# Cross-attention with a side context, then a quantised FFN, per batch

A Trainium2 kernel in raw Bass, and a series of changes to it. Each change is traced through the code, then its result is given.

The kernel runs 16 batches through four overlapped stages: in step t each engine works on L = t+2, A = t+1, Bt = t and C = t-1. SP moves data, Pool does normalisation arithmetic and segment sums, ACT copies and evaluates Ln, Exp and Square, the vector engine does statistics and reductions, and PE does matmuls and transposes into eight PSUM banks. `run` peels the first and last steps, where stages out of range are `None`, and puts the middle ones two per pass in a `Fori`. Many buffers have two slots chosen by batch parity. Between engines, order comes only from semaphores: `Signal.of` turns a batch and a position k into a count, a register expression inside the loop, and `back(n)` names the batch whose use of a buffer must be over.

## The inputs

The reference program's inputs, by name, type and shape:

~~~text
x: float32 [16, 128, 512]
ctx_1024: float32 [16, 128, 256]
L0_xattn_Wq: float32 [512, 512]
L0_xattn_bq: float32 [512]
L0_xattn_Wk: float32 [256, 512]
L0_xattn_bk: float32 [512]
L0_xattn_Wv: float32 [256, 512]
L0_xattn_bv: float32 [512]
L0_xattn_Wkv_dca: float32 [256, 1024]
L0_xattn_bkv_dca: float32 [1024]
L0_xattn_qn_w: float32 [32]
L0_xattn_qn_b: float32 [32]
L0_xattn_kn_w: float32 [32]
L0_xattn_kn_b: float32 [32]
L0_xattn_kn_dca_w: float32 [32]
L0_xattn_kn_dca_b: float32 [32]
L0_xattn_Wo: float32 [512, 512]
L0_xattn_bo: float32 [512]
L0_ffn_kernel: float32 [512, 512]
L0_ffn_bias: float32 [512]
~~~

## The kernel

This version passes the check below. Parts that the changes do not touch are left out, as marked.

~~~python
from contextlib import ExitStack
import numpy as np
import concourse.bass as bass
from concourse import mybir
FP32 = mybir.dt.float32
FP32R = mybir.dt.float32r
FP16 = mybir.dt.float16
BF16 = mybir.dt.bfloat16
I32 = mybir.dt.int32
ALU = mybir.AluOpType
ACT = mybir.ActivationFunctionType
AX = mybir.AxisListType
class Batch:
    def __init__(self, const, reg=None):
        self.const, self.reg = const, reg
        self.parity = const % 2
    def back(self, n):
        return Batch(self.const - n, self.reg)
    def has(self, n):
        return self.reg is not None or self.const >= n
    def index(self):
        return self.const if self.reg is None else self.reg * 2 + self.const
    def scaled(self, n, k):
        if self.reg is None:
            return n * self.const + k
        return self.reg * (2 * n) + (n * self.const + k)
class Signal:
    def __init__(self, sem, per_batch=1, step=1):
        self.sem, self.n, self.step = sem, per_batch, step
    def of(self, batch, k=None):
        k = self.n if k is None else k
        return self.sem, batch.scaled(self.n * self.step, k * self.step)
class ParitySignal:
    def __init__(self, sems):
        self.sems = sems
    def sem(self, batch):
        return self.sems[batch.parity]
    def of(self, batch):
        return self.sems[batch.parity], batch.scaled(8, 16 - 8 * batch.parity)
def xattn_ffn(nc, x, ctx, Wq, bq, Wk, bk, Wv, bv, Wkv_dca, bkv_dca, qn_w, qn_b, kn_w, kn_b,
              kn_dca_w, kn_dca_b, Wo, bo, ffn_kernel, ffn_bias, out, dca_scratch):
    B, T, D = x.shape
    CD = ctx.shape[2]
    DCA = 16
    MAIN = ctx.shape[1] - DCA
    H = 16
    HD = D // H
    P = 128
    XC, YC = D // P, CD // P
    G = 4
    HG = H // G
    VW = 2 * HD + 2
    SCALE = float(HD) ** -0.5
    LN_EPS, HEAD_EPS = 1e-5, 1e-6
    QMAX = 127.0
    TINY = 1e-30
    ROUND = 1.5 * 2.0 ** 23
    EXPONENT = 0x7F800000
    with ExitStack() as stack:
        def sb(name, shape, dt=FP32):
            return stack.enter_context(nc.sbuf_tensor(name, shape, dt))
        def signal(name, per_batch=1, step=1):
            return Signal(stack.enter_context(nc.semaphore(name)), per_batch, step)
        def parity_signal(name):
            return ParitySignal([stack.enter_context(nc.semaphore(f"{name}{p}")) for p in range(2)])
        bank = [stack.enter_context(nc.psum_tensor(f"bank{i}", [P, 512], FP32)) for i in range(8)]
# ... lines 67 to 121 left out
        probs = bias_rows[:, 0:2].rearrange("p a (h n) -> p a h n", n=P)
        k_raw = sb("k_raw", [P, 2, D])
        v_aug = sb("v_aug", [P, 2, H, VW])
        qk_ss, qk_small = sb("qk_ss", [P, 2, H]), sb("qk_small", [P, 6, 2, H])
# ... lines 126 to 129 left out
        neg_max = sb("neg_max", [P, H, 2])
        max_parts = sb("max_parts", [P, P], BF16)
        maxT = sb("maxT", [P, P], BF16)
        rden = sb("rden", [P, 2, HG, 2])
        seg_out = sb("seg_out", [P, 2, HG, 2, HD])
        cT_hi, cT_lo = sb("cT_hi", [P, XC, P], FP32R), sb("cT_lo", [P, XC, P], FP32R)
        f_stat, f_mv, f_small = sb("f_stat", [P, 6]), sb("f_mv", [P, 2]), sb("f_small", [P, 16])
        f_int = sb("f_int", [P, D], BF16)
        f_intT = sb("f_intT", [P, XC, P], BF16)
        spare = sb("spare", [P, 2])
        carrier = [(spare[0:1, i:i + 1], minus_round[0:1], minus_round[0:1]) for i in range(2)]
        dca_in, wd_in, wkv_in, wq_in, wo_in = (signal(n) for n in ("dca_in", "wd_in", "wkv_in", "wq_in", "wo_in"))
        biases_in, norms_in, bv_in = signal("biases_in"), signal("norms_in"), signal("bv_in")
        ffn_in, dca_stored = signal("ffn_in"), signal("dca_stored")
        pool_steps, dve_steps = signal("pool_steps"), signal("dve_steps")
        idents_made, tiles_made, sel_made = signal("idents_made"), signal("tiles_made"), signal("sel_made")
        ydcaT_ready, ydcaT_copied = signal("ydcaT_ready"), signal("ydcaT_copied")
        wd_centred, wkv_centred, wq_centred = signal("wd_centred"), signal("wkv_centred"), signal("wq_centred")
        kvdca_ready, kvdca_copied = signal("kvdca_ready"), signal("kvdca_copied")
        whi_ready, wlo_ready = signal("whi_ready"), signal("wlo_ready")
# ... lines 150 to 153 left out
        x_loaded, y_loaded = parity_signal("x_loaded"), parity_signal("y_loaded")
        kdca_loaded, vdca_loaded = parity_signal("kdca_loaded"), parity_signal("vdca_loaded")
        ln1_steps = signal("ln1_steps", 8)
        ln1_ln, ln1_exp = signal("ln1_ln"), signal("ln1_exp")
        xn_ready, xplus_ready = signal("xn_ready"), signal("xplus_ready")
# ... lines 159 to 185 left out
        attn_ready, x1_ready = signal("attn_ready"), signal("x1_ready")
        ln2_steps = signal("ln2_steps", 11)
        ln2_ln, ln2_exp = signal("ln2_ln"), signal("ln2_exp")
        fcent_ready, frnd_ready, fint_ready = signal("fcent_ready"), signal("frnd_ready"), signal("fint_ready")
# ... lines 190 to 192 left out
        yrnd_ready, u_ready, result_ready = signal("yrnd_ready"), signal("u_ready"), signal("result_ready")
        stored = signal("stored", 1, 16)
        block = stack.enter_context(nc.Block())
        def stages(t, reg=None):
            found = []
            for ahead in (2, 1, 0, -1):
                c = t + ahead
                found.append(Batch(c, reg) if reg is not None or 0 <= c < B else None)
            return found
        def carry_waits(engine, batch):
            if batch.reg is not None:
                engine.tensor_tensor(*carrier[engine is nc.gpsimd], ALU.add)
        def run(engine, step):
            first, last = 2, B - 3
            for t in range(-2, first):
                step(*stages(t))
            pairs = (last - first + 1) // 2
            with engine.Fori(0, pairs) as j:
                step(*stages(first, j))
                step(*stages(first + 1, j))
            for t in range(first + 2 * pairs, B + 1):
                step(*stages(t))
        @block.sync
        def _(sp):
            def load(into, dst, src):
                sp.dma_start(dst, src).then_inc(into.sem, 16)
            def row(v, n=P):
                return v.rearrange("(a n) -> a n", a=1).to_broadcast([n, v.shape[0]])
            def heads(w, half):
                return w.rearrange("p (h s d) -> p h s d", h=H // 2, s=2)[:, :, half, :]
            for j in range(2):
                for i in range(8):
                    load(dca_in, y_dca[DCA * i:DCA * (i + 1), j], ctx[8 * j + i, MAIN:, :])
            load(wd_in, wd_raw[:].rearrange("p c s n -> p c (s n)"), Wkv_dca.rearrange("(c p) n -> p c n", p=P))
            for i in range(2):
                sp.dma_start(x_in[:, i], x[i]).then_inc(x_loaded.sems[i], 16)
                sp.dma_start(y_in[:, i], ctx[i]).then_inc(y_loaded.sems[i], 16)
            load(biases_in, bias_rows[:, 0], row(bq))
            for n, b in enumerate((bk, bv)):
# ... lines 232 to 253 left out
                         src[:, HG * c:HG * (c + 1), 1, :])
            load(bv_in, bv_rows[4:8, :], bkv_dca[D:2 * D].rearrange("(c n) -> c n", n=P))
            load(bv_in, bo_row[:], row(bo))
            load(ffn_in, fk_raw[:], ffn_kernel.rearrange("(c p) n -> p c n", p=P))
            load(ffn_in, fb_row[:], row(ffn_bias))
            sp.wait_ge(kvdca_copied.sem, 4)
            sp.dma_start(dca_scratch.rearrange("(j p) s n -> p j (s n)", p=P),
                         kv_dca[:].rearrange("p j s n -> p j (s n)")).then_inc(dca_stored.sem, 16)
            sp.wait_ge(dca_stored.sem, 16)
            dca_rows = dca_scratch.rearrange("(b r) s n -> b r s n", r=DCA)
            def step(L, A, Bt, C):
                if L is not None and L.has(2):
                    prev = L.back(2)
                    sp.wait_ge(*xn_ready.of(prev))
                    sp.wait_ge(*xplus_ready.of(prev))
                    sp.dma_start(x_in[:, L.parity], x[L.index()]).then_inc(x_loaded.sem(L), 16)
                    sp.wait_ge(*yT_ready.of(prev))
                    sp.dma_start(y_in[:, L.parity], ctx[L.index()]).then_inc(y_loaded.sem(L), 16)
                if A is not None:
                    p = A.parity
                    if A.has(2):
                        sp.wait_ge(*kt_ready.of(A.back(2)))
                        sp.wait_ge(*ksq_ready.of(A.back(2)))
                    sp.dma_start(k_raw[MAIN:P, p], dca_rows[A.index(), :, 0]).then_inc(kdca_loaded.sem(A), 16)
                    if A.has(2):
                        sp.wait_ge(*pv_ready.of(A.back(2)))
                    sp.dma_start(v_aug[MAIN:P, p, :, HD:2 * HD],
                                 dca_rows[A.index(), :, 1].rearrange("p (h d) -> p h d", d=HD)
                                 ).then_inc(vdca_loaded.sem(A), 16)
                if C is not None:
                    sp.wait_ge(*result_ready.of(C))
                    sp.dma_start(out[C.index()], result).then_inc(stored.sem, 16)
            sp.wait_ge(tiles_made.sem, 5)
            run(sp, step)
            sp.wait_ge(stored.sem, 16 * B)
        @block.gpsimd
        def _(pool):
            g = nc.gpsimd
            idents = (ident, ident16, identb)
            for t in idents:
                g.memset(t[:], 0.0).then_inc(pool_steps.sem, 1)
            pool.wait_ge(pool_steps.sem, 3)
            for t in idents:
                g.affine_select(out=t[:], in_=t[:], compare_op=ALU.not_equal, fill=1.0, base=0,
                                pattern=[[-1, P]], channel_multiplier=1).then_inc(idents_made.sem, 1)
            g.memset(v_aug[:], 0.0).then_inc(pool_steps.sem, 1)
            g.memset(ones3[:], 0.0).then_inc(pool_steps.sem, 1)
            g.memset(sel[:], 0.0).then_inc(pool_steps.sem, 1)
            pool.wait_ge(pool_steps.sem, 6)
            g.memset(v_aug[:, :, :, 2 * HD + 1:VW], 1.0).then_inc(pool_steps.sem, 1)
            pool.wait_ge(pool_steps.sem, 7)
            g.memset(v_aug[0:MAIN, :, :, 2 * HD + 1:VW], 0.0).then_inc(tiles_made.sem, 1)
            g.memset(v_aug[0:MAIN, :, :, 2 * HD:2 * HD + 1], 1.0).then_inc(tiles_made.sem, 1)
            g.memset(ones3[0:3, :], 1.0).then_inc(tiles_made.sem, 1)
            g.memset(minus_round[:], -ROUND).then_inc(tiles_made.sem, 1)
            g.memset(max_parts[:], 0.0).then_inc(tiles_made.sem, 1)
            for n, r0 in enumerate((0, 32)):
                pool.wait_ge(tiles_made.sem, 5)
                if n:
                    pool.wait_ge(sel_made.sem, 2)
                for seg, lo, hi in ((0, 0, MAIN), (1, MAIN, P)):
                    part = sel[:, :, lo:hi]
                    g.affine_select(out=part, in_=part, compare_op=ALU.not_equal, fill=1.0, base=-seg - r0,
                                    pattern=[[-2, H], [0, hi - lo]], channel_multiplier=1).then_inc(sel_made.sem, 1)
            pool.wait_ge(fabs_ready.sem, 1)
            g.partition_all_reduce(fk_scale[:], fk_abs[:, 3], P, bass.bass_isa.ReduceOp.max).then_inc(fmax_ready.sem, 1)
            pool.wait_ge(gains_ready.sem, 4)
            pool.wait_ge(out_bias_ready.sem, 1)
            pool.wait_ge(ffn_quantised.sem, 2)
            pool.wait_ge(wlo_ready.sem, 4)
            pool.wait_ge(dca_stored.sem, 16)
            def step(L, A, Bt, C):
                if C is not None:
                    pool.wait_ge(*ln2_steps.of(C, 3))
                    if C.has(1):
                        pool.wait_ge(*frnd_ready.of(C.back(1)))
                    carry_waits(g, C)
                    g.tensor_scalar(f_cent, x1[:, C.parity], f_small[:, 0:1], 1.0, ALU.add, ALU.mult
                                    ).then_inc(fcent_ready.sem, 1)
                if C is not None:
                    pool.wait_ge(*ln2_steps.of(C, 10))
                    if C.has(1):
                        pool.wait_ge(*fint_ready.of(C.back(1)))
                    carry_waits(g, C)
                    g.tensor_scalar(f_rnd, f_cent, f_small[:, 8:9], ROUND, ALU.mult, ALU.add
                                    ).then_inc(frnd_ready.sem, 1)
                def affine(which, tile_t, tile_w, tile_n, gain, shift, t_ready, w_ready, hi_used, lo_used, n_ready):
                    pool.wait_ge(*t_ready.of(A))
                    g.tensor_tensor(tile_w, tile_t, gain[:], ALU.mult).then_inc(w_ready.sem, 1)
                    pool.wait_ge(*w_ready.of(A))
                    if A.has(1):
                        pool.wait_ge(*hi_used.of(A.back(1)))
                        pool.wait_ge(*lo_used.of(A.back(1)))
                    g.tensor_tensor(tile_n, tile_w, shift[:], ALU.add).then_inc(n_ready.sem, 1)
                def combine(gr):
                    pool.wait_ge(*seg_ready.of(Bt, gr + 1))
                    if Bt.has(1):
                        pool.wait_ge(*cT_ready.of(Bt.back(1)))
                    g.tensor_tensor(ctx_out[:, HG * gr:HG * (gr + 1)], seg_out[:, gr % 2, :, 0], seg_out[:, gr % 2, :, 1],
                                    ALU.add).then_inc(ctx_ready.sem, 1)
                if Bt is not None:
                    combine(0)
                if A is not None:
                    affine("k", k_t, k_w, k_n, k_gain, k_shift, kt_ready, kw_ready, khi_ready, klo_ready, kn_ready)
                if Bt is not None:
                    combine(1)
                if L is not None:
                    p = L.parity
                    pool.wait_ge(*ln1_steps.of(L, 8))
                    if L.has(2):
                        pool.wait_ge(*xT_ready.of(L.back(2)))
                    carry_waits(g, L)
                    g.tensor_scalar(x_norm[:, p], x_in[:, p], x_small[:, 0:1], x_small[:, 5:6], ALU.add, ALU.mult
                                    ).then_inc(xn_ready.sem, 1)
                if Bt is not None:
                    combine(2)
                    combine(3)
                if A is not None:
                    affine("q", q_t, q_w, q_n, q_gain, q_shift, qt_ready, qw_ready, qhi_ready, qlo_ready, qn_ready)
                if C is not None:
                    pool.wait_ge(*z_ready.of(C))
                    if C.has(1):
                        pool.wait_ge(*yrnd_ready.of(C.back(1)))
                    g.tensor_tensor(f_y, f_z, fb_row[:], ALU.add).then_inc(y_ready.sem, 1)
                if L is not None:
                    p = L.parity
                    if L.has(2):
                        pool.wait_ge(*x1_ready.of(L.back(2)))
                    g.tensor_tensor(x_plus[:, p], x_in[:, p], out_bias[:], ALU.add).then_inc(xplus_ready.sem, 1)
                if C is not None:
                    pool.wait_ge(*yscale_steps.of(C))
                    if C.has(1):
                        pool.wait_ge(*u_ready.of(C.back(1)))
                    carry_waits(g, C)
                    g.tensor_scalar(f_yr, f_y, f_small[:, 13:14], ROUND, ALU.mult, ALU.add
                                    ).then_inc(yrnd_ready.sem, 1)
            run(pool, step)
        @block.scalar
        def _(act):
            s = nc.scalar
            def copy(dst, src):
                return s.activation(dst, src, ACT.Copy)
            s.preload_act_table_set("natural_log_exp_and_others")
            act.wait_ge(ydcaT_ready.sem, 1)
            copy(y_dcaT[:].rearrange("p j c n -> p (j c n)"), bank[0][:, :]).then_inc(ydcaT_copied.sem, 1)
            for j in range(2):
                act.wait_ge(kvdca_ready.sem, j + 1)
                copy(kv_dca[:, j, 1], bank[3 + 2 * j][:, :]).then_inc(kvdca_copied.sem, 1)
            act.wait_ge(wkv_centred.sem, 2)
            copy(wk_hi[:], wkv_raw[:, :, 0]).then_inc(whi_ready.sem, 1)
            copy(wv_hi[:], wkv_raw[:, :, 1]).then_inc(whi_ready.sem, 1)
            act.wait_ge(wq_centred.sem, XC)
# ... lines 406 to 408 left out
            act.wait_ge(gains_ready.sem, 4)
            act.wait_ge(tiles_made.sem, 5)
            act.wait_ge(bias_split_ready.sem, 2)
            act.wait_ge(wlo_ready.sem, 4)
            act.wait_ge(outb_ready.sem, 1)
            act.wait_ge(dca_stored.sem, 16)
            def step(L, A, Bt, C):
                def rsqrt(small, ln_at, exp_at, src, sig_in, ln_sig, exp_sig, batch, k):
                    act.wait_ge(*sig_in.of(batch, k))
                    s.activation(ln_at, src, ACT.Ln).then_inc(ln_sig.sem, 1)
                    act.wait_ge(*ln_sig.of(batch))
                    s.activation(exp_at, ln_at, ACT.Exp, scale=-0.5).then_inc(exp_sig.sem, 1)
                if C is not None:
                    rsqrt(f_small, f_small[:, 2:3], f_small[:, 3:4], f_small[:, 1:2], ln2_steps, ln2_ln, ln2_exp, C, 4)
                if A is not None:
                    act.wait_ge(*yT_ready.of(A))
                    if A.has(1):
                        act.wait_ge(*v_ready.of(A.back(1)))
                    copy(yT_hi[:].rearrange("p c n -> p (c n)"), bank[1][:, 0:CD]).then_inc(yhi_ready.sem, 1)
                    act.wait_ge(*xT_ready.of(A))
                    if A.has(1):
                        act.wait_ge(*q_ready.of(A.back(1)))
                    copy(xT_hi[:].rearrange("p c n -> p (c n)"), bank[0][:, :]).then_inc(xhi_ready.sem, 1)
                if A is not None:
                    act.wait_ge(*k_ready.of(A))
                    if A.has(2):
                        act.wait_ge(*kt_ready.of(A.back(2)))
                    copy(k_raw[0:MAIN, A.parity], bank[3][0:MAIN, :]).then_inc(kraw_ready.sem, 1)
                if Bt is not None:
                    act.wait_ge(*maxP_ready.of(Bt))
                    if Bt.has(1):
                        act.wait_ge(*shifted_ready.of(Bt.back(1)))
                    copy(maxT[:], bank[7][:, :].bitcast(BF16)[:, 0:P]).then_inc(maxT_ready.sem, 1)
                if A is not None:
                    act.wait_ge(*kraw_ready.of(A))
                    act.wait_ge(*kdca_loaded.of(A))
                    if A.has(1):
                        act.wait_ge(*kss_ready.of(A.back(1)))
                    s.activation(k_sq, k_raw[:, A.parity], ACT.Square).then_inc(ksq_ready.sem, 1)
                if L is not None:
                    rsqrt(x_small, x_small[:, 2:3], x_small[:, 3:4], x_small[:, 1:2], ln1_steps, ln1_ln, ln1_exp, L, 4)
                def expo(gr):
                    act.wait_ge(*shifted_ready.of(Bt, gr + 1))
                    if gr >= 2:
                        act.wait_ge(*pv_ready.of(Bt, gr - 1))
                    elif Bt.has(1):
                        act.wait_ge(*pv_ready.of(Bt.back(1), gr + 3))
                    s.activation(probs[:, gr % 2].rearrange("p h n -> p (h n)"), bank[4 + gr % 2][:, :], ACT.Exp,
                                 scale=exp_scale[:, 0:1]).then_inc(probs_ready.sem, 1)
                if Bt is not None:
# ... lines 459 to 467 left out
                if C is not None:
                    act.wait_ge(*frnd_ready.of(C))
                    if C.has(1):
                        act.wait_ge(*fT_ready.of(C.back(1)))
                    s.activation(f_int[:], f_rnd, ACT.Identity, bias=minus_round[:, 0:1]).then_inc(fint_ready.sem, 1)
                if A is not None:
                    act.wait_ge(*head_steps.of(A, 1))
# ... lines 475 to 479 left out
                if A is not None:
# ... lines 481 to 483 left out
                    copy(v_aug[0:MAIN, A.parity, :, 0:HD],
                         bank[3][0:MAIN, :].rearrange("p (h d) -> p h d", d=HD)).then_inc(vaug_ready.sem, 1)
                if C is not None:
                    act.wait_ge(*fT_ready.of(C))
# ... lines 488 to 511 left out
                if C is not None:
                    act.wait_ge(*yrnd_ready.of(C))
                    if C.has(1):
                        act.wait_ge(*result_ready.of(C.back(1)))
                    s.activation(f_u, f_yr, ACT.Relu, bias=minus_round[:, 0:1]).then_inc(u_ready.sem, 1)
                if A is not None:
                    act.wait_ge(*qstackT_ready.of(A, 2))
# ... lines 519 to 522 left out
        def _(dve):
            v = nc.vector
            count = [0]
            def link(ins):
                count[0] += 1
                ins.then_inc(dve_steps.sem, 1)
                dve.wait_ge(dve_steps.sem, count[0])
            def grouped(ap):
                return ap.rearrange("p (h d) -> p h d", d=HD)
            def wide(ap):
                return ap.unsqueeze(2).to_broadcast([P, ap.shape[1], HD])
            def centre(w, at, done=None):
                link(v.tensor_reduce(head_mean[:, at], grouped(w), AX.X, ALU.add))
                link(v.tensor_scalar(head_mean[:, at], head_mean[:, at], 1.0 / HD, None, ALU.mult))
                last = v.tensor_tensor(grouped(w), grouped(w), wide(head_mean[:, at]), ALU.subtract)
                if done is None:
                    link(last)
                else:
                    last.then_inc(done.sem, 1)
# ... lines 542 to 557 left out
            for c in range(XC):
                centre(wq_raw[:, c], c, wq_centred)
            dve.wait_ge(idents_made.sem, 3)
            for n in range(2):
                rest = bias_rows[:, n]
# ... lines 563 to 597 left out
            dve.wait_ge(outb_ready.sem, 1)
            v.tensor_tensor(out_bias[:], bank[7][:, :], bo_row[:], ALU.add).then_inc(out_bias_ready.sem, 1)
            dve.wait_ge(ffn_in.sem, 32)
            link(v.tensor_scalar(fk_abs.bitcast(I32), fk_raw[:].bitcast(I32), 0x7FFFFFFF, None, ALU.bitwise_and))
# ... lines 602 to 618 left out
            v.tensor_scalar(fk_int[:], fk_raw[:], ROUND, None, ALU.subtract).then_inc(ffn_quantised.sem, 1)
            def chain(batch, steps, k, ins):
                ins.then_inc(steps.sem, 1)
                dve.wait_ge(*steps.of(batch, k))
            def refine(batch, steps, k, var, guess, tmp1, tmp2, root):
                chain(batch, steps, k, v.scalar_tensor_tensor(tmp1, guess, -0.5, var, ALU.mult, ALU.mult))
                chain(batch, steps, k + 1, v.tensor_tensor(tmp2, tmp1, guess, ALU.mult))
                chain(batch, steps, k + 2, v.scalar_tensor_tensor(root, tmp2, 1.5, guess, ALU.add, ALU.mult))
            def step(L, A, Bt, C):
                def maxima(gr):
                    dve.wait_ge(*scores_ready.of(Bt, gr + 1))
                    if Bt.has(1):
                        dve.wait_ge(*maxlo_ready.of(Bt.back(1)))
                    s4 = bank[4 + gr % 2][:, :].rearrange("p (h n) -> p h n", n=P)
                    for seg, lo, hi in ((0, 0, MAIN), (1, MAIN, P)):
                        v.tensor_reduce(neg_max[:, HG * gr:HG * (gr + 1), seg], s4[:, :, lo:hi], AX.X, ALU.max,
                                        negate=True).then_inc(max_ready.sem, 1)
                def normalise(gr):
                    dve.wait_ge(*pv_ready.of(Bt, gr + 1))
                    pv = bank[6 + gr % 2][:, 0:HG * VW].rearrange("p (h n) -> p h n", n=VW)
                    v.reciprocal(rden[:, gr % 2], pv[:, :, 2 * HD:VW]).then_inc(rden_ready.sem, 1)
                    dve.wait_ge(*rden_ready.of(Bt, gr + 1))
                    if gr >= 2:
                        dve.wait_ge(*ctx_ready.of(Bt, gr - 1))
                    elif Bt.has(1):
                        dve.wait_ge(*ctx_ready.of(Bt.back(1), gr + 3))
                    v.tensor_tensor(seg_out[:, gr % 2], pv[:, :, 0:2 * HD].rearrange("p h (s d) -> p h s d", d=HD),
                                    rden[:, gr % 2].unsqueeze(3).to_broadcast([P, HG, 2, HD]), ALU.mult
                                    ).then_inc(seg_ready.sem, 1)
                if C is not None:
                    p = C.parity
                    dve.wait_ge(*x1_ready.of(C))
                    if C.has(1):
                        dve.wait_ge(*result_ready.of(C.back(1)))
                    v.bn_stats(f_stat[:], x1[:, p]).then_inc(ln2_steps.sem, 1)
                    dve.wait_ge(*ln2_steps.of(C, 1))
                    carry_waits(v, C)
                    chain(C, ln2_steps, 2, v.bn_aggr(f_mv[:], f_stat[:]))
                    v.tensor_scalar(f_small[:, 0:1], f_mv[:, 0:1], -1.0, None, ALU.mult).then_inc(ln2_steps.sem, 1)
                    v.tensor_scalar(f_small[:, 1:2], f_mv[:, 1:2], LN_EPS, None, ALU.add).then_inc(ln2_steps.sem, 1)
                if Bt is not None:
                    maxima(0)
                    maxima(1)
                if A is not None:
                    dve.wait_ge(*yhi_ready.of(A))
                    if A.has(1):
# ... lines 665 to 686 left out
                if C is not None:
# ... lines 688 to 691 left out
                    chain(C, ln2_steps, 8, v.tensor_reduce(f_small[:, 7:8], f_cent, AX.X, ALU.max,
                                                           apply_absolute_value=True))
                    chain(C, ln2_steps, 9, v.tensor_scalar(f_small[:, 9:10], f_small[:, 7:8], TINY, 1.0 / QMAX,
                                                           ALU.max, ALU.mult))
                    v.reciprocal(f_small[:, 8:9], f_small[:, 9:10]).then_inc(ln2_steps.sem, 1)
                    v.tensor_tensor(f_small[:, 10:11], f_small[:, 9:10], f_small[:, 6:7], ALU.mult
                                    ).then_inc(ln2_steps.sem, 1)
                if A is not None:
                    p = A.parity
                    dve.wait_ge(*ksq_ready.of(A))
                    if A.has(1):
                        dve.wait_ge(*head_steps.of(A.back(1), 1))
                    v.tensor_reduce(qk_ss[:, 1], grouped(k_sq), AX.X, ALU.add).then_inc(kss_ready.sem, 1)
                if L is not None:
                    p = L.parity
                    dve.wait_ge(*x_loaded.of(L))
                    if L.has(1):
                        dve.wait_ge(*xn_ready.of(L.back(1)))
                    v.bn_stats(x_stat[:], x_in[:, p]).then_inc(ln1_steps.sem, 1)
                    dve.wait_ge(*ln1_steps.of(L, 1))
                    carry_waits(v, L)
                    chain(L, ln1_steps, 2, v.bn_aggr(x_mv[:], x_stat[:]))
                    v.tensor_scalar(x_small[:, 0:1], x_mv[:, 0:1], -1.0, None, ALU.mult).then_inc(ln1_steps.sem, 1)
                    v.tensor_scalar(x_small[:, 1:2], x_mv[:, 1:2], LN_EPS, None, ALU.add).then_inc(ln1_steps.sem, 1)
                if A is not None:
                    dve.wait_ge(*qsq_ready.of(A))
                    v.tensor_reduce(qk_ss[:, 0], grouped(q_sq), AX.X, ALU.add).then_inc(qss_ready.sem, 1)
                    dve.wait_ge(*qss_ready.of(A))
                    dve.wait_ge(*kss_ready.of(A))
                    if A.has(1):
                        dve.wait_ge(*qt_ready.of(A.back(1)))
                        dve.wait_ge(*kt_ready.of(A.back(1)))
                    chain(A, head_steps, 1, v.tensor_scalar(qk_small[:, 0], qk_ss[:], 1.0 / HD, HEAD_EPS,
                                                            ALU.mult, ALU.add))
                if Bt is not None:
                    normalise(0)
# ... lines 728 to 742 left out
                if L is not None:
                    dve.wait_ge(*ln1_exp.of(L))
                    refine(L, ln1_steps, 5, x_small[:, 1:2], x_small[:, 3:4], x_small[:, 4:5], x_small[:, 6:7],
                           x_small[:, 5:6])
                    v.tensor_scalar(x_small[:, 7:8], x_small[:, 5:6], 1.0, None, ALU.mult).then_inc(ln1_steps.sem, 1)
                if Bt is not None:
                    normalise(2)
                    normalise(3)
                def low_and_double(n_ready_hi, parts, src, lo_at, dup_dst, dup_src, lo_sig, parts_sig):
                    dve.wait_ge(*n_ready_hi.of(A))
                    v.tensor_tensor(parts[:, :, lo_at], grouped(src), parts[:, :, 0], ALU.subtract
                                    ).then_inc(lo_sig.sem, 1)
                    dve.wait_ge(*lo_sig.of(A))
                    v.tensor_copy(dup_dst, dup_src).then_inc(parts_sig.sem, 1)
                def stack_half0(bk, T_ready, dst, done, used):
                    dve.wait_ge(*T_ready.of(A, 1))
                    if A.has(2):
                        dve.wait_ge(*shifted_ready.of(A.back(2)))
                    v.tensor_copy(dst[:, A.parity, 0:8].rearrange("p h n -> p (h n)"), bank[bk][:, :].bitcast(FP16)
                                  ).then_inc(done.sem, 1)
                if A is not None:
                    low_and_double(khi_ready, k_parts, k_n, 1, k_parts[:, :, 2:4], k_parts[:, :, 0:2],
                                   klo_ready, kparts_ready)
                if C is not None:
                    dve.wait_ge(*ffn_ready.of(C))
                    dve.wait_ge(*ln2_steps.of(C))
                    if C.has(1):
                        dve.wait_ge(*y_ready.of(C.back(1)))
                    v.scalar_tensor_tensor(f_z, bank[0][:, :], f_small[:, 10:11], fk_scale[:], ALU.mult, ALU.mult
                                           ).then_inc(z_ready.sem, 1)
                if Bt is not None:
                    dve.wait_ge(*chi_ready.of(Bt))
                    if Bt.has(1):
                        dve.wait_ge(*attn_ready.of(Bt.back(1)))
                    v.tensor_tensor(cT_lo[:].rearrange("p c n -> p (c n)"), bank[6][:, :],
# ... lines 778 to 806 left out
        def _(pe):
            mm, tr = nc.tensor.matmul, nc.tensor.transpose
            def split_product(dst, xT_h, xT_l, w_h, w_l, chunks, bias, m):
                first = True
                if bias is not None:
                    mm(dst, ones3[:, 0:m], bias, start=True, stop=False)
                    first = False
                for c in range(chunks):
                    for a, w in ((xT_h, w_h), (xT_h, w_l), (xT_l, w_h)):
                        last = mm(dst, a[:, c, 0:m], w[:, c, :], start=first,
                                  stop=c == chunks - 1 and a is xT_l)
                        first = False
                return last
            pe.wait_ge(idents_made.sem, 3)
            pe.wait_ge(dca_in.sem, 16 * 16)
            for j in range(2):
# ... lines 823 to 839 left out
            last.then_inc(outb_ready.sem, 1)
            pe.wait_ge(tiles_made.sem, 5)
            pe.wait_ge(wlo_ready.sem, 4)
            pe.wait_ge(bias_split_ready.sem, 2)
# ... lines 844 to 846 left out
            pe.wait_ge(ffn_quantised.sem, 2)
            def step(L, A, Bt, C):
                if Bt is not None:
                    p = Bt.parity
# ... lines 851 to 864 left out
                if A is not None:
# ... lines 866 to 871 left out
                    last.then_inc(yT_ready.sem, 1)
                    pe.wait_ge(*xn_ready.of(A))
                    if A.has(1):
                        pe.wait_ge(*qstack1_ready.of(A.back(1)))
                    for c in range(XC):
                        last = tr(bank[0][:, P * c:P * (c + 1)], x_norm[:, p, P * c:P * (c + 1)], ident[:])
                    last.then_inc(xT_ready.sem, 1)
                    pe.wait_ge(*yhi_ready.of(A))
                    pe.wait_ge(*ylo_ready.of(A))
# ... lines 881 to 884 left out
                def shifted(gr):
                    if gr >= 2:
                        pe.wait_ge(*probs_ready.of(Bt, gr - 1))
                    for h in range(HG):
                        hh = HG * gr + h
                        at = bank[4 + gr % 2][:, P * h:P * (h + 1)]
                        mm(at, k_stack[:, Bt.parity, hh], q_stack[:, Bt.parity, hh], start=True, stop=False)
                        last = mm(at, sel[:, hh], maxT[:], start=False, stop=True)
                    last.then_inc(shifted_ready.sem, 1)
# ... lines 894 to 950 left out
                def stacks(parts, half, bk, T_ready):
                    for h in range(8):
                        last = tr(bank[bk][:, :].bitcast(FP16)[:, P * h:P * (h + 1)],
                                  parts[:, 8 * half + h].rearrange("p s d -> p (s d)"), ident16[:])
                    last.then_inc(T_ready.sem, 1)
# ... lines 956 to 981 left out
_INS = ["x", "ctx_1024", "L0_xattn_Wq", "L0_xattn_bq", "L0_xattn_Wk", "L0_xattn_bk", "L0_xattn_Wv", "L0_xattn_bv",
        "L0_xattn_Wkv_dca", "L0_xattn_bkv_dca", "L0_xattn_qn_w", "L0_xattn_qn_b", "L0_xattn_kn_w", "L0_xattn_kn_b",
        "L0_xattn_kn_dca_w", "L0_xattn_kn_dca_b", "L0_xattn_Wo", "L0_xattn_bo", "L0_ffn_kernel", "L0_ffn_bias"]
def kernel(**inputs):
# ... lines 986 to 989 left out
    for name in _INS:
        a = np.ascontiguousarray(inputs[name])
        arrays[f"in_{name}"] = a
        args.append(nc.dram_tensor(f"in_{name}", a.shape, mybir.dt.from_np(a.dtype), kind="ExternalInput").ap())
    shape = tuple(arrays["in_x"].shape)
    out = nc.dram_tensor("out_0", shape, FP32, kind="ExternalOutput").ap()
    scratch = nc.dram_tensor("dca_scratch", (256, 2, shape[2]), FP32, kind="Internal").ap()
# ... lines 997 to 1000 left out
~~~

## The check

Each version is built for the chip and then run in the instruction-level simulator with its race detector on. The run must end, and the outputs must be finite and agree with the reference within bounds. A version can fail by a data race (a PSUM bank conflict among them), a semaphore race, a deadlock, NaN or inf, wrong values, a read of memory that it has not written, or a refusal by the build. The simulator fills memory that was never written with NaN and refuses most reads of bytes that still belong to an earlier tile.

## Change 1, to the kernel above

This one passes the check and is taken as given; a later change starts from it.

~~~diff
--- before.py
+++ after.py
@@ -136,8 +136,6 @@
         f_stat, f_mv, f_small = sb("f_stat", [P, 6]), sb("f_mv", [P, 2]), sb("f_small", [P, 16])
         f_int = sb("f_int", [P, D], BF16)
         f_intT = sb("f_intT", [P, XC, P], BF16)
-        spare = sb("spare", [P, 2])
-        carrier = [(spare[0:1, i:i + 1], minus_round[0:1], minus_round[0:1]) for i in range(2)]
         dca_in, wd_in, wkv_in, wq_in, wo_in = (signal(n) for n in ("dca_in", "wd_in", "wkv_in", "wq_in", "wo_in"))
         biases_in, norms_in, bv_in = signal("biases_in"), signal("norms_in"), signal("bv_in")
         ffn_in, dca_stored = signal("ffn_in"), signal("dca_stored")
@@ -199,18 +197,15 @@
                 c = t + ahead
                 found.append(Batch(c, reg) if reg is not None or 0 <= c < B else None)
             return found
-        def carry_waits(engine, batch):
-            if batch.reg is not None:
-                engine.tensor_tensor(*carrier[engine is nc.gpsimd], ALU.add)
         def run(engine, step):
-            first, last = 2, B - 3
-            for t in range(-2, first):
+            for t in (-2, -1, 0):
                 step(*stages(t))
-            pairs = (last - first + 1) // 2
+            last = B - 3
+            pairs = (last - 1) // 2
             with engine.Fori(0, pairs) as j:
-                step(*stages(first, j))
-                step(*stages(first + 1, j))
-            for t in range(first + 2 * pairs, B + 1):
+                step(*stages(1, j))
+                step(*stages(2, j))
+            for t in range(1 + 2 * pairs, B + 1):
                 step(*stages(t))
         @block.sync
         def _(sp):
@@ -260,7 +255,6 @@
             sp.dma_start(dca_scratch.rearrange("(j p) s n -> p j (s n)", p=P),
                          kv_dca[:].rearrange("p j s n -> p j (s n)")).then_inc(dca_stored.sem, 16)
             sp.wait_ge(dca_stored.sem, 16)
-            dca_rows = dca_scratch.rearrange("(b r) s n -> b r s n", r=DCA)
             def step(L, A, Bt, C):
                 if L is not None and L.has(2):
                     prev = L.back(2)
@@ -271,14 +265,14 @@
                     sp.dma_start(y_in[:, L.parity], ctx[L.index()]).then_inc(y_loaded.sem(L), 16)
                 if A is not None:
                     p = A.parity
+                    row0 = A.index() * DCA
                     if A.has(2):
                         sp.wait_ge(*kt_ready.of(A.back(2)))
                         sp.wait_ge(*ksq_ready.of(A.back(2)))
-                    sp.dma_start(k_raw[MAIN:P, p], dca_rows[A.index(), :, 0]).then_inc(kdca_loaded.sem(A), 16)
-                    if A.has(2):
                         sp.wait_ge(*pv_ready.of(A.back(2)))
+                    sp.dma_start(k_raw[MAIN:P, p], dca_scratch[bass.ds(row0, DCA), 0, :]).then_inc(kdca_loaded.sem(A), 16)
                     sp.dma_start(v_aug[MAIN:P, p, :, HD:2 * HD],
-                                 dca_rows[A.index(), :, 1].rearrange("p (h d) -> p h d", d=HD)
+                                 dca_scratch[bass.ds(row0, DCA), 1, :].rearrange("p (h d) -> p h d", d=HD)
                                  ).then_inc(vdca_loaded.sem(A), 16)
                 if C is not None:
                     sp.wait_ge(*result_ready.of(C))
@@ -324,17 +318,17 @@
             pool.wait_ge(dca_stored.sem, 16)
             def step(L, A, Bt, C):
                 if C is not None:
+                    pool.wait_ge(tiles_made.sem, 5)
                     pool.wait_ge(*ln2_steps.of(C, 3))
                     if C.has(1):
                         pool.wait_ge(*frnd_ready.of(C.back(1)))
-                    carry_waits(g, C)
                     g.tensor_scalar(f_cent, x1[:, C.parity], f_small[:, 0:1], 1.0, ALU.add, ALU.mult
                                     ).then_inc(fcent_ready.sem, 1)
                 if C is not None:
+                    pool.wait_ge(tiles_made.sem, 5)
                     pool.wait_ge(*ln2_steps.of(C, 10))
                     if C.has(1):
                         pool.wait_ge(*fint_ready.of(C.back(1)))
-                    carry_waits(g, C)
                     g.tensor_scalar(f_rnd, f_cent, f_small[:, 8:9], ROUND, ALU.mult, ALU.add
                                     ).then_inc(frnd_ready.sem, 1)
                 def affine(which, tile_t, tile_w, tile_n, gain, shift, t_ready, w_ready, hi_used, lo_used, n_ready):
@@ -359,10 +353,10 @@
                     combine(1)
                 if L is not None:
                     p = L.parity
+                    pool.wait_ge(tiles_made.sem, 5)
                     pool.wait_ge(*ln1_steps.of(L, 8))
                     if L.has(2):
                         pool.wait_ge(*xT_ready.of(L.back(2)))
-                    carry_waits(g, L)
                     g.tensor_scalar(x_norm[:, p], x_in[:, p], x_small[:, 0:1], x_small[:, 5:6], ALU.add, ALU.mult
                                     ).then_inc(xn_ready.sem, 1)
                 if Bt is not None:
@@ -381,10 +375,10 @@
                         pool.wait_ge(*x1_ready.of(L.back(2)))
                     g.tensor_tensor(x_plus[:, p], x_in[:, p], out_bias[:], ALU.add).then_inc(xplus_ready.sem, 1)
                 if C is not None:
+                    pool.wait_ge(tiles_made.sem, 5)
                     pool.wait_ge(*yscale_steps.of(C))
                     if C.has(1):
                         pool.wait_ge(*u_ready.of(C.back(1)))
-                    carry_waits(g, C)
                     g.tensor_scalar(f_yr, f_y, f_small[:, 13:14], ROUND, ALU.mult, ALU.add
                                     ).then_inc(yrnd_ready.sem, 1)
             run(pool, step)
@@ -651,8 +645,8 @@
                     if C.has(1):
                         dve.wait_ge(*result_ready.of(C.back(1)))
                     v.bn_stats(f_stat[:], x1[:, p]).then_inc(ln2_steps.sem, 1)
+                    dve.wait_ge(idents_made.sem, 3)
                     dve.wait_ge(*ln2_steps.of(C, 1))
-                    carry_waits(v, C)
                     chain(C, ln2_steps, 2, v.bn_aggr(f_mv[:], f_stat[:]))
                     v.tensor_scalar(f_small[:, 0:1], f_mv[:, 0:1], -1.0, None, ALU.mult).then_inc(ln2_steps.sem, 1)
                     v.tensor_scalar(f_small[:, 1:2], f_mv[:, 1:2], LN_EPS, None, ALU.add).then_inc(ln2_steps.sem, 1)
@@ -708,8 +702,8 @@
                     if L.has(1):
                         dve.wait_ge(*xn_ready.of(L.back(1)))
                     v.bn_stats(x_stat[:], x_in[:, p]).then_inc(ln1_steps.sem, 1)
+                    dve.wait_ge(idents_made.sem, 3)
                     dve.wait_ge(*ln1_steps.of(L, 1))
-                    carry_waits(v, L)
                     chain(L, ln1_steps, 2, v.bn_aggr(x_mv[:], x_stat[:]))
                     v.tensor_scalar(x_small[:, 0:1], x_mv[:, 0:1], -1.0, None, ALU.mult).then_inc(ln1_steps.sem, 1)
                     v.tensor_scalar(x_small[:, 1:2], x_mv[:, 1:2], LN_EPS, None, ALU.add).then_inc(ln1_steps.sem, 1)
~~~

## Change 2, on top of change 1

This one passes the check and is taken as given; a later change starts from it.

~~~diff
--- before.py
+++ after.py
@@ -318,7 +318,6 @@
             pool.wait_ge(dca_stored.sem, 16)
             def step(L, A, Bt, C):
                 if C is not None:
-                    pool.wait_ge(tiles_made.sem, 5)
                     pool.wait_ge(*ln2_steps.of(C, 3))
                     if C.has(1):
                         pool.wait_ge(*frnd_ready.of(C.back(1)))
~~~

## Change 3, to the kernel above

~~~diff
--- before.py
+++ after.py
@@ -203,14 +203,14 @@
             if batch.reg is not None:
                 engine.tensor_tensor(*carrier[engine is nc.gpsimd], ALU.add)
         def run(engine, step):
-            first, last = 2, B - 3
-            for t in range(-2, first):
+            for t in (-2, -1, 0):
                 step(*stages(t))
-            pairs = (last - first + 1) // 2
+            last = B - 3
+            pairs = (last - 1) // 2
             with engine.Fori(0, pairs) as j:
-                step(*stages(first, j))
-                step(*stages(first + 1, j))
-            for t in range(first + 2 * pairs, B + 1):
+                step(*stages(1, j))
+                step(*stages(2, j))
+            for t in range(1 + 2 * pairs, B + 1):
                 step(*stages(t))
         @block.sync
         def _(sp):
@@ -327,7 +327,6 @@
                     pool.wait_ge(*ln2_steps.of(C, 3))
                     if C.has(1):
                         pool.wait_ge(*frnd_ready.of(C.back(1)))
-                    carry_waits(g, C)
                     g.tensor_scalar(f_cent, x1[:, C.parity], f_small[:, 0:1], 1.0, ALU.add, ALU.mult
                                     ).then_inc(fcent_ready.sem, 1)
                 if C is not None:
~~~

The change starts the `Fori` at step 1 instead of 2 and removes `carry_waits(g, C)` before Pool's `f_cent` instruction. Two things are to be checked: whether the peeled steps and the `Fori` cover each batch once with valid counts from `back`, and whether the `f_cent` `tensor_scalar` in the loop is held until `ln2_steps` and `frnd_ready` reach their counts.

B is 16 (`ctx[8 * j + i` with j below 2 and i below 8), so `last` is 13 and `pairs` is 6. The peeled steps are -2, -1 and 0, the loop covers 1 to 12, and the tail covers 13 to 16. L runs from 0 in step -2 to 15 in step 13, and C from 0 in step 1 to 15 in step 16, each once. In the first pass `C.back(1)` is `Batch(-1, reg)`; `has(1)` is true because `reg` is set, and with default k the count is 2nj - n + n, which is 0 at j = 0 and 2n at j = 1. `Bt.back(2)` is `Batch(-1, reg)` too, and `result_ready` is asked there for 0 at j = 0; stages L and A go back no further than batch 0. A pass advances every index by 2, so the constant's parity stays right.

The removed `carry_waits(g, C)` was a `tensor_tensor` from `minus_round` into `spare`, with no increment. Both `f_cent` waits remain directly ahead of it in Pool's stream. `ln2_steps.of(C, 3)` asks for 11C+3, and the third increment of a batch is the write of `f_small[:, 0:1]`. `frnd_ready.of(C.back(1))` asks for C, which `f_rnd` of batch C-1 reaches after reading `f_cent`. The `tensor_scalar` cannot issue below either count.

Verdict: it passes the check.

Result: the version passed the check.

## Change 4, on top of change 3

~~~diff
--- before.py
+++ after.py
@@ -327,6 +327,7 @@
                     pool.wait_ge(*ln2_steps.of(C, 3))
                     if C.has(1):
                         pool.wait_ge(*frnd_ready.of(C.back(1)))
+                    carry_waits(g, C)
                     g.tensor_scalar(f_cent, x1[:, C.parity], f_small[:, 0:1], 1.0, ALU.add, ALU.mult
                                     ).then_inc(fcent_ready.sem, 1)
                 if C is not None:
@@ -356,15 +357,6 @@
                     affine("k", k_t, k_w, k_n, k_gain, k_shift, kt_ready, kw_ready, khi_ready, klo_ready, kn_ready)
                 if Bt is not None:
                     combine(1)
-                if L is not None:
-                    p = L.parity
-                    pool.wait_ge(*ln1_steps.of(L, 8))
-                    if L.has(2):
-                        pool.wait_ge(*xT_ready.of(L.back(2)))
-                    carry_waits(g, L)
-                    g.tensor_scalar(x_norm[:, p], x_in[:, p], x_small[:, 0:1], x_small[:, 5:6], ALU.add, ALU.mult
-                                    ).then_inc(xn_ready.sem, 1)
-                if Bt is not None:
                     combine(2)
                     combine(3)
                 if A is not None:
~~~

The change restores `carry_waits(g, C)` before Pool's `f_cent` instruction and deletes the `L` block between `combine(1)` and `combine(2)`, which wrote `x_norm` and incremented `xn_ready`. Two things are to be checked: whether `f_cent` is written only after `ln2_steps` and `frnd_ready` reach their counts, and whether `xn_ready` reaches every count that the sync, vector and tensor engines wait for.

`f_cent` keeps `pool.wait_ge(*ln2_steps.of(C, 3))`, count 11C+3, and `frnd_ready.of(C.back(1))`, count C, in Pool's stream ahead of it. The restored `carry_waits(g, C)` adds only a read of `minus_round` and a write to `spare` behind those waits. This place holds.

The deleted block held the one printed `.then_inc(xn_ready.sem, 1)`, so `xn_ready` stays at 0. In step -1 A is batch 0, and PE reaches `pe.wait_ge(*xn_ready.of(A))`, which asks for 1. PE stops there, and the transposes that would raise `xT_ready` stand behind it. ACT then stops in the same step at `act.wait_ge(*xT_ready.of(A))`, so `xhi_ready` stays at 0 as well. The vector engine's `xn_ready.of(L.back(1))` at L = 1 also asks for 1. SP gets as far as step 0, where L is 2 and `prev` is 0, and `sp.wait_ge(*xn_ready.of(prev))` again asks for 1.

Pool has no instruction left that could supply the count. `x_norm` also loses its writer, but PE's wait stands before the transposes that read it, so that read is never reached. Batch 0 never leaves stage A.

Verdict: it deadlocks.

Result: the version deadlocked.

~~~text
DeadlockException: Deadlock detected!
simulate(): machine quiescent with 24 timeline(s) still parked — deadlock:
  core 0 I-112: parked on SemWait { wait: SyncWait { sync_type: semaphore, id: 144, ant_name: Some("xn_ready"), wait_mode: sem_ge_imm, wait_value: Some(1), wait_reg: None }, receive_overhead_ns: 0 }
  core 0 I-1239: parked on SemWait { wait: SyncWait { sync_type: semaphore, id: 150, ant_name: Some("xhi_ready"), wait_mode: sem_ge_imm, wait_value: Some(1), wait_reg: None }, receive_overhead_ns: 7 }
  core 0 I-1241: parked on DeviceAcquire { device: Engine { engine: DVE, component: WAIT_STAGE }, role: OTHER, parts: DeviceParts { mask: 65535, mode: 0 } }
  core 0 I-1243: parked on DeviceAcquire { device: Engine { engine: DVE, component: WAIT_STAGE }, role: OTHER, parts: DeviceParts { mask: 65535, mode: 0 } }
[cut]
~~~

## Change 5, on top of change 2

~~~diff
--- before.py
+++ after.py
@@ -265,11 +265,11 @@
                     sp.dma_start(y_in[:, L.parity], ctx[L.index()]).then_inc(y_loaded.sem(L), 16)
                 if A is not None:
                     p = A.parity
-                    row0 = A.index() * DCA
                     if A.has(2):
                         sp.wait_ge(*kt_ready.of(A.back(2)))
                         sp.wait_ge(*ksq_ready.of(A.back(2)))
                         sp.wait_ge(*pv_ready.of(A.back(2)))
+                    row0 = A.index() * DCA
                     sp.dma_start(k_raw[MAIN:P, p], dca_scratch[bass.ds(row0, DCA), 0, :]).then_inc(kdca_loaded.sem(A), 16)
                     sp.dma_start(v_aug[MAIN:P, p, :, HD:2 * HD],
                                  dca_scratch[bass.ds(row0, DCA), 1, :].rearrange("p (h d) -> p h d", d=HD)
@@ -323,8 +323,14 @@
                         pool.wait_ge(*frnd_ready.of(C.back(1)))
                     g.tensor_scalar(f_cent, x1[:, C.parity], f_small[:, 0:1], 1.0, ALU.add, ALU.mult
                                     ).then_inc(fcent_ready.sem, 1)
-                if C is not None:
-                    pool.wait_ge(tiles_made.sem, 5)
+                if L is not None:
+                    p = L.parity
+                    pool.wait_ge(*ln1_steps.of(L, 8))
+                    if L.has(2):
+                        pool.wait_ge(*xT_ready.of(L.back(2)))
+                    g.tensor_scalar(x_norm[:, p], x_in[:, p], x_small[:, 0:1], x_small[:, 5:6], ALU.add, ALU.mult
+                                    ).then_inc(xn_ready.sem, 1)
+                if C is not None:
                     pool.wait_ge(*ln2_steps.of(C, 10))
                     if C.has(1):
                         pool.wait_ge(*fint_ready.of(C.back(1)))
@@ -350,15 +356,6 @@
                     affine("k", k_t, k_w, k_n, k_gain, k_shift, kt_ready, kw_ready, khi_ready, klo_ready, kn_ready)
                 if Bt is not None:
                     combine(1)
-                if L is not None:
-                    p = L.parity
-                    pool.wait_ge(tiles_made.sem, 5)
-                    pool.wait_ge(*ln1_steps.of(L, 8))
-                    if L.has(2):
-                        pool.wait_ge(*xT_ready.of(L.back(2)))
-                    g.tensor_scalar(x_norm[:, p], x_in[:, p], x_small[:, 0:1], x_small[:, 5:6], ALU.add, ALU.mult
-                                    ).then_inc(xn_ready.sem, 1)
-                if Bt is not None:
                     combine(2)
                     combine(3)
                 if A is not None:
@@ -374,7 +371,6 @@
                         pool.wait_ge(*x1_ready.of(L.back(2)))
                     g.tensor_tensor(x_plus[:, p], x_in[:, p], out_bias[:], ALU.add).then_inc(xplus_ready.sem, 1)
                 if C is not None:
-                    pool.wait_ge(tiles_made.sem, 5)
                     pool.wait_ge(*yscale_steps.of(C))
                     if C.has(1):
                         pool.wait_ge(*u_ready.of(C.back(1)))
@@ -386,7 +382,6 @@
             s = nc.scalar
             def copy(dst, src):
                 return s.activation(dst, src, ACT.Copy)
-            s.preload_act_table_set("natural_log_exp_and_others")
             act.wait_ge(ydcaT_ready.sem, 1)
             copy(y_dcaT[:].rearrange("p j c n -> p (j c n)"), bank[0][:, :]).then_inc(ydcaT_copied.sem, 1)
             for j in range(2):
@@ -422,6 +417,8 @@
                     if A.has(1):
                         act.wait_ge(*q_ready.of(A.back(1)))
                     copy(xT_hi[:].rearrange("p c n -> p (c n)"), bank[0][:, :]).then_inc(xhi_ready.sem, 1)
+                if L is not None:
+                    rsqrt(x_small, x_small[:, 2:3], x_small[:, 3:4], x_small[:, 1:2], ln1_steps, ln1_ln, ln1_exp, L, 4)
                 if A is not None:
                     act.wait_ge(*k_ready.of(A))
                     if A.has(2):
@@ -438,8 +435,6 @@
                     if A.has(1):
                         act.wait_ge(*kss_ready.of(A.back(1)))
                     s.activation(k_sq, k_raw[:, A.parity], ACT.Square).then_inc(ksq_ready.sem, 1)
-                if L is not None:
-                    rsqrt(x_small, x_small[:, 2:3], x_small[:, 3:4], x_small[:, 1:2], ln1_steps, ln1_ln, ln1_exp, L, 4)
                 def expo(gr):
                     act.wait_ge(*shifted_ready.of(Bt, gr + 1))
                     if gr >= 2:
@@ -643,9 +638,7 @@
                     dve.wait_ge(*x1_ready.of(C))
                     if C.has(1):
                         dve.wait_ge(*result_ready.of(C.back(1)))
-                    v.bn_stats(f_stat[:], x1[:, p]).then_inc(ln2_steps.sem, 1)
-                    dve.wait_ge(idents_made.sem, 3)
-                    dve.wait_ge(*ln2_steps.of(C, 1))
+                    chain(C, ln2_steps, 1, v.bn_stats(f_stat[:], x1[:, p]))
                     chain(C, ln2_steps, 2, v.bn_aggr(f_mv[:], f_stat[:]))
                     v.tensor_scalar(f_small[:, 0:1], f_mv[:, 0:1], -1.0, None, ALU.mult).then_inc(ln2_steps.sem, 1)
                     v.tensor_scalar(f_small[:, 1:2], f_mv[:, 1:2], LN_EPS, None, ALU.add).then_inc(ln2_steps.sem, 1)
@@ -700,9 +693,7 @@
                     dve.wait_ge(*x_loaded.of(L))
                     if L.has(1):
                         dve.wait_ge(*xn_ready.of(L.back(1)))
-                    v.bn_stats(x_stat[:], x_in[:, p]).then_inc(ln1_steps.sem, 1)
-                    dve.wait_ge(idents_made.sem, 3)
-                    dve.wait_ge(*ln1_steps.of(L, 1))
+                    chain(L, ln1_steps, 1, v.bn_stats(x_stat[:], x_in[:, p]))
                     chain(L, ln1_steps, 2, v.bn_aggr(x_mv[:], x_stat[:]))
                     v.tensor_scalar(x_small[:, 0:1], x_mv[:, 0:1], -1.0, None, ALU.mult).then_inc(ln1_steps.sem, 1)
                     v.tensor_scalar(x_small[:, 1:2], x_mv[:, 1:2], LN_EPS, None, ALU.add).then_inc(ln1_steps.sem, 1)
@@ -758,7 +749,6 @@
                                    klo_ready, kparts_ready)
                 if C is not None:
                     dve.wait_ge(*ffn_ready.of(C))
-                    dve.wait_ge(*ln2_steps.of(C))
                     if C.has(1):
                         dve.wait_ge(*y_ready.of(C.back(1)))
                     v.scalar_tensor_tensor(f_z, bank[0][:, :], f_small[:, 10:11], fk_scale[:], ALU.mult, ALU.mult
~~~

The change moves Pool's `x_norm` block before `f_rnd` and ACT's `L` `rsqrt` before the `k_raw` copy, and drops several constant waits, the table preload and the `ln2_steps` wait before `f_z`. Two things are to be checked: whether `ln1_steps` can reach 8 without anything that follows `x_norm` on Pool, and whether it can reach 4 before ACT issues `k_sq`.

In step -1 L is 1, A is 0, and Bt and C are `None`. Pool's `x_norm` for L = 1 asks `ln1_steps` for 16 and now stands ahead of `f_rnd` and the `affine` calls. The four vector-engine instructions that take the count from 8 to 12 wait on `x_loaded`, on `xn_ready` at 1, given by Pool in step -2, and on their own increments; none needs a later Pool result. From step 1 on, `f_int` on ACT depends on `f_rnd` behind `x_norm`, and `f_z` lacks its `ln2_steps` wait. C is `None` until then, so neither is met first.

ACT's order in step -1 is now the `yT_hi` and `xT_hi` copies, `rsqrt` for L, the `k_raw` copy, then `k_sq`. That `rsqrt` opens with `act.wait_ge(*sig_in.of(batch, k))`, which asks `ln1_steps` for 8 + 4 = 12; batch 0 left it at 8. The vector engine makes increments 9 to 12 only after `dve.wait_ge(*ksq_ready.of(A))`, which asks for 1.

`ksq_ready` is raised by `k_sq`, behind the stopped `rsqrt`. ACT waits for the vector engine and the vector engine for ACT; `kraw_ready` stays at 0, and Pool never sees 16.

Verdict: it deadlocks.

Result: the version deadlocked.

~~~text
DeadlockException: Deadlock detected!
simulate(): machine quiescent with 28 timeline(s) still parked — deadlock:
  core 0 I-1260: parked on SemWait { wait: SyncWait { sync_type: semaphore, id: 157, ant_name: Some("ksq_ready"), wait_mode: sem_ge_imm, wait_value: Some(1), wait_reg: None }, receive_overhead_ns: 7 }
  core 0 I-1262: parked on DeviceAcquire { device: Engine { engine: DVE, component: WAIT_STAGE }, role: OTHER, parts: DeviceParts { mask: 65535, mode: 0 } }
  core 0 I-128: parked on SemWait { wait: SyncWait { sync_type: semaphore, id: 144, ant_name: Some("xn_ready"), wait_mode: sem_ge_reg, wait_value: None, wait_reg: Some("SP_tmp_125") }, receive_overhead_ns: 0 }
  core 0 I-2254: parked on DeviceAcquire { device: Engine { engine: PE, component: WAIT_STAGE }, role: OTHER, parts: DeviceParts { mask: 65535, mode: 0 } }
[cut]
~~~
